# A change to a kernel

A Trainium2 kernel in Tile for eight cores. Each change is traced through the code before it is run; then its result is given, and at the end why.

## The inputs

From the reference program:

~~~python
kernel_name = 'mk_adaln_d1_jaxref_r8_25ebad'
~~~

The reference program's inputs, by name, type and shape, before any split over the cores:

~~~text
L0_attn_hidden_states: bfloat16 [8, 256, 256]
L0_attn_Wq: bfloat16 [256, 256]
L0_attn_Wk: bfloat16 [64, 256]
L0_attn_Wv: bfloat16 [64, 256]
L0_attn_Wo: bfloat16 [256, 256]
L0_ffn_gate_w: bfloat16 [16, 256]
L0_ffn_expert_bias: bfloat16 [16]
L0_ffn_w1: bfloat16 [16, 256, 176]
L0_ffn_w2: bfloat16 [16, 176, 256]
L0_ffn_w3: bfloat16 [16, 256, 176]
L0_ffn_sw1: bfloat16 [256, 352]
L0_ffn_sw2: bfloat16 [352, 256]
L0_ffn_sw3: bfloat16 [256, 352]
L0_c: bfloat16 [8, 256]
L0_wmod: bfloat16 [256, 1536]
~~~

## The kernel

This version passes the check below.

~~~python
import numpy as np
import ml_dtypes
import concourse.bass as bass
from concourse import mybir
from concourse.libnrt import PhysicalAddress, get_dma_mask_from_physical, logical_to_physical_core_id
BF = mybir.dt.bfloat16
F32 = mybir.dt.float32
AF = mybir.ActivationFunctionType
OP = mybir.AluOpType
AX = mybir.AxisListType
EIGHT = ("core_a", "core_b", "hbm")
def input_shard_spec():
    return {
        "L0_attn_hidden_states": (EIGHT, None, None),
        "L0_c": (EIGHT, None),
    }
def _rope_tables():
    inv = (1.0 / np.float32(1000000.0) ** (np.arange(0, 32, 2, dtype=np.float32) / np.float32(32))).astype(np.float32)
    fr = np.arange(256, dtype=np.float32)[:, None] * inv[None, :]
    cos = np.concatenate([np.cos(fr), np.cos(fr)], 1)
    sin = np.concatenate([-np.sin(fr), np.sin(fr)], 1)
    t = np.stack([cos, sin], 1).astype(np.float32)
    return np.ascontiguousarray(t.reshape(2, 128, 2, 32).transpose(1, 0, 2, 3).reshape(128, 128)).astype(ml_dtypes.bfloat16)
NEG = -30000.0
C_ID, C_MA, C_MB, C_B20, C_B21, C_L, C_F = range(7)
def _consts():
    c = np.zeros((128, 7, 128), np.float32)
    c[:, C_ID] = np.eye(128)
    r = np.arange(128) % 64
    w = np.arange(128)
    c[:, C_MA] = np.where(w[None] <= r[:, None], 0.0, NEG)
    c[:, C_MB] = np.where((w[None] >= r[:, None] + 1) & (w[None] <= r[:, None] + 64), 0.0, NEG)
    t = np.arange(128)
    b20 = np.zeros((128, 128))
    b20[t[64:], t[64:] - 64] = 1
    b20[:64, 0] = 1
    b21 = np.zeros((128, 128))
    b21[t[:64], t[:64] + 64] = 1
    b21[64:, 0] = 1
    c[:, C_B20] = b20
    c[:, C_B21] = b21
    c[:, C_L, 127] = 1
    c[:, C_F, 0] = 1
    return c.reshape(128, 7 * 128).astype(ml_dtypes.bfloat16)
def kernel(tc, ins, outs):
    nc = tc.nc
    out = outs[0]
    x_d = ins["L0_attn_hidden_states"]
    c_d = ins["L0_c"]
    V, S, G, T, SP = nc.vector, nc.scalar, nc.gpsimd, nc.tensor, nc.sync
    const_d = nc.inline_tensor(_consts(), name="k_consts")
    rope_d = nc.inline_tensor(_rope_tables(), name="k_rope")
    with tc.sbuf_pool(name="sb", bufs=1) as sb, tc.psum_pool(name="ps", bufs=1) as pp:
        def bank(n, shape, dt=F32, name="bank"):
            return pp.tile(shape, dt, tag=f"b{n}", name=name)
        def t(shape, dt, name):
            return sb.tile(shape, dt, name=name, tag=name)
        with tc.manual_schedule(engines={ET.PE, ET.Activation, ET.DVE, ET.Pool, ET.SP}):
            _body(tc, nc, ins, out, t, bank, sb, const_d, rope_d)
ET = mybir.EngineType
def _body(tc, nc, ins, out, t, bank, sb, const_d, rope_d):
    x_d = ins["L0_attn_hidden_states"]
    c_d = ins["L0_c"]
    V, S, G, T, SP = nc.vector, nc.scalar, nc.gpsimd, nc.tensor, nc.sync
    S.preload_act_table_set("exp_and_others")
    cT = t([128, 2], BF, "cT")
    G.dma_start(out=cT[:], in_=c_d[0].rearrange("(p j) -> p j", p=128))
    x = t([128, 2, 256], BF, "x")
    SP.dma_start(out=x[:], in_=x_d[0].rearrange("(t p) f -> p t f", p=128))
    wq = t([128, 2, 256], BF, "wq")
    S.dma_start(out=wq[:], in_=ins["L0_attn_Wq"][:, :].rearrange("(t p) f -> p t f", p=128))
    wmod = t([128, 2, 1536], BF, "wmod")
    wmod_v = ins["L0_wmod"][:, :].rearrange("(p j) f -> p j f", p=128)
    SP.dma_start(out=wmod[:, :, 0:512], in_=wmod_v[:, :, 0:512])
    wkv = t([128, 256], BF, "wkv")
    S.dma_start(out=wkv[0:64, :], in_=ins["L0_attn_Wk"][:, :])
    SP.dma_start(out=wkv[64:128, :], in_=ins["L0_attn_Wv"][:, :])
    rope = t([128, 2, 2, 32], BF, "rope")
    SP.dma_start(out=rope[:], in_=rope_d[:, :].rearrange("p (a b c) -> p a b c", a=2, b=2))
    idt = t([128, 128], BF, "idt")
    idn = idt[:]
    G.memset(idn, 0.0)
    G.affine_select(out=idn, in_=idn, compare_op=OP.not_equal, fill=1.0, base=0, pattern=[[-1, 128]], channel_multiplier=1)
    cen = t([128, 128], BF, "cen")
    G.tensor_copy(cen[:], idn)
    for p0 in (64, 96):
        G.tensor_scalar(cen[p0:p0 + 32, p0:p0 + 32], idt[p0:p0 + 32, p0:p0 + 32], -1.0 / 32, None, OP.add)
    con = t([128, 7, 128], BF, "con")
    SP.dma_start(out=con[:], in_=const_d[:, :].rearrange("p (a b) -> p a b", a=7))
    SP.dma_start(out=wmod[:, :, 512:1536], in_=wmod_v[:, :, 512:1536])
    wo = t([128, 2, 256], BF, "wo")
    SP.dma_start(out=wo[:], in_=ins["L0_attn_Wo"][:, :].rearrange("(t p) f -> p t f", p=128))
    gw = t([16, 256], BF, "gw")
    SP.dma_start(out=gw[:], in_=ins["L0_ffn_gate_w"][:, :])
    eb = t([128, 16], BF, "eb")
    SP.dma_start(out=eb[:], in_=ins["L0_ffn_expert_bias"][:].unsqueeze(0).to_broadcast([128, 16]))
    sw13 = t([128, 2, 2, 352], BF, "sw13")
    SP.dma_start(out=sw13[:, 0], in_=ins["L0_ffn_sw1"][:, :].rearrange("(j p) f -> p j f", p=128))
    SP.dma_start(out=sw13[:, 1], in_=ins["L0_ffn_sw3"][:, :].rearrange("(j p) f -> p j f", p=128))
    w13 = t([128, 2, 2, 16, 176], BF, "w13")
    for m, nm_ in ((0, "L0_ffn_w1"), (1, "L0_ffn_w3")):
        v = ins[nm_][:, :, :].rearrange("e (j p) i -> j p e i", p=128)
        for j in range(2):
            SP.dma_start(out=w13[:, m, j], in_=v[j])
    sw2 = t([128, 3, 256], BF, "sw2")
    SP.dma_start(out=sw2[:, 0:2], in_=ins["L0_ffn_sw2"][0:256, :].rearrange("(t p) d -> p t d", p=128))
    SP.dma_start(out=sw2[0:96, 2], in_=ins["L0_ffn_sw2"][256:352, :])
    w2 = t([128, 22, 256], BF, "w2")
    w2v = ins["L0_ffn_w2"][:, :, :].rearrange("e i d -> (e i) d").rearrange("(p t) d -> p t d", p=128)
    SP.dma_start(out=w2[:], in_=w2v)
    vn = t([128, 2, 2, 33], BF, "vn")
    G.memset(vn[:, :, :, 32:33], 1.0)
    g3 = t([128, 25, 256], BF, "g3")
    G.memset(g3[96:128, 24], 0.0)
    cmp = t([128, 2, 4, 4], F32, "cmp")
    G.memset(cmp[:], 0.0)
    mhalf = t([128, 1], F32, "mhalf")
    G.memset(mhalf[:], -0.5)
    st = t([128, 2, 6], F32, "st")
    mv = t([128, 2, 2], F32, "mv")
    ve = t([128, 2], F32, "ve")
    rs = t([128, 2], F32, "rs")
    std = t([128, 2], BF, "std")
    xc = t([128, 2, 256], BF, "xc")
    th = t([128, 2], F32, "th")
    S.activation(th[:], cT[:], AF.Tanh, scale=0.5)
    ch = t([128, 2], F32, "ch")
    scf = t([128, 2], F32, "scf")
    sc = t([128, 3, 2], BF, "sc")
    res = t([128, 2, 2], F32, "res")
    for tt in range(2):
        V.bn_stats(st[:, tt], x[:, tt])
    G.tensor_scalar(ch[:], cT[:], 0.5, None, OP.mult)
    V.scalar_tensor_tensor(scf[:], th[:], 1.0, ch[:], OP.add, OP.mult)
    for tt in range(2):
        V.bn_aggr(mv[:, tt], st[:, tt])
    V.tensor_copy(sc[:, 0], scf[:])
    for tt in range(2):
        V.tensor_scalar(xc[:, tt], x[:, tt], mv[:, tt, 0:1], None, OP.subtract)
    G.tensor_scalar(ve[:], mv[:, :, 1], 1e-5, None, OP.add)
    G.tensor_tensor(rs[:], ve[:], mhalf[:, 0:1].to_broadcast([128, 2]), OP.pow)
    G.tensor_tensor(std[:], ve[:], rs[:], OP.mult)
    G.tensor_tensor(res[:, 0], scf[:], sc[:, 0], OP.subtract)
    G.tensor_copy(sc[:, 1], res[:, 0])
    G.tensor_tensor(res[:, 1], res[:, 0], sc[:, 1], OP.subtract)
    G.tensor_copy(sc[:, 2], res[:, 1])
    scb = t([128, 3, 2, 128], BF, "scb")
    G.tensor_copy(scb[:], sc[:].unsqueeze(3).to_broadcast([128, 3, 2, 128]))
    wqkvT = t([128, 2, 384], BF, "wqkvT")
    wps = bank(1, [128, 2, 256], BF, name="wT_ps")
    wps2 = bank(6, [128, 2, 128], name="wT2_ps")
    for j in range(2):
        for ot in range(2):
            T.transpose(wps[:, j, ot * 128:(ot + 1) * 128], wq[:, ot, j * 128:(j + 1) * 128], idn)
    S.copy(wqkvT[:, :, 0:256], wps[:])
    hps = []
    def xtrans(tt):
        ps = [bank(n, [128, 128], BF, name="hT_ps") for n in ((2, 7), (3, 5))[tt]]
        hps.append(ps)
        for j in range(2):
            T.transpose(ps[j][:], xc[:, tt, j * 128:(j + 1) * 128], idn)
    mps = bank(0, [128, 512], name="mod_ps")
    for n in (2, 3, 0, 1):
        for k in range(2):
            T.matmul(mps[:, n:n + 1], wmod[:, k, n * 128:(n + 1) * 128], sc[:, 0, k:k + 1], start=(k == 0), stop=(k == 1))
    xtrans(0)
    for j in range(2):
        T.matmul(wps2[:, j], wkv[:, j * 128:(j + 1) * 128], cen[:], start=True, stop=True)
    S.copy(wqkvT[:, :, 256:384], wps2[:])
    xtrans(1)
    sab = t([128, 2], BF, "sab")
    ca1 = t([128, 2], F32, "ca1")
    V.tensor_scalar(ca1[:], mps[:, 2:4], 1.0, None, OP.add)
    V.tensor_copy(sab[:], mps[:, 0:2])
    hT = t([128, 2, 256], BF, "hT")
    for tt in range(2):
        S.activation(hT[:, 1, tt * 128:(tt + 1) * 128], hps[tt][1][:], AF.Identity, scale=ca1[:, 1:2])
        V.tensor_scalar(hT[:, 0, tt * 128:(tt + 1) * 128], hps[tt][0][:], ca1[:, 0:1], None, OP.mult)
    bps = bank(1, [1, 384], name="bias_ps")
    for j in range(2):
        T.matmul(bps[:], sab[:, j:j + 1], wqkvT[:, j], start=(j == 0), stop=(j == 1))
    biasr = t([1, 384], BF, "biasr")
    V.tensor_copy(biasr[:], bps[:])
    qps = []
    for tt in range(2):
        qp = bank(4 + tt, [128, 384], name="qkv_ps")
        qps.append(qp)
        for j in range(2):
            T.matmul(qp[:], hT[:, j, tt * 128:(tt + 1) * 128], wqkvT[:, j], start=(j == 0), stop=False)
        if tt == 0:
            for z in range(2):
                T.matmul(mps[0:1, 128 + z * 128: 256 + z * 128], std[:, z:z + 1], idn, start=True, stop=True, skip_group_check=True)
            stdr = t([1, 256], BF, "stdr")
            S.copy(stdr[:], mps[0:1, 128:384])
    for tt in range(2):
        T.matmul(qps[tt][:], stdr[:, tt * 128:(tt + 1) * 128], biasr[:], start=False, stop=True)
    m23 = bank(6, [128, 10], name="mod2_ps")
    m2 = m23[:, 0:6].rearrange("p (j n) -> p j n", j=2)
    m3 = m23[:, 6:10]
    for j in range(2):
        for k in range(2):
            T.matmul(m2[:, j], wmod[:, k, 512 + j * 128: 512 + (j + 1) * 128], sc[:, :, k], start=(k == 0), stop=(k == 1))
    gas = t([128, 2], F32, "gas")
    gaf = t([128, 2], F32, "gaf")
    gb = t([128, 256], F32, "gb")
    def floor_mag(eng, dst, g, shape, name):
        for f in floor_steps(eng, dst, g, shape, name):
            f()
    def floor_steps(eng, dst, g, shape, name):
        ab = t(shape, F32, name + "_ab")
        sn = t(shape, F32, name + "_sn")
        return [
            lambda: eng.tensor_scalar(ab[:], g[:], 0.25, -0.25, OP.max, OP.add),
            lambda: eng.tensor_scalar(sn[:], g[:], -0.25, None, OP.min),
            lambda: eng.tensor_tensor(ab[:], ab[:], sn[:], OP.add),
            lambda: eng.tensor_scalar(sn[:], g[:], 0.0, 0.5, OP.is_ge, OP.mult),
            lambda: eng.tensor_tensor(dst[:], ab[:], sn[:], OP.add),
        ]
    sps = []
    for i in range(4):
        sp = bank(i, [128, 4, 128], name="s_ps")
        sps.append(sp)
        T.matmul(sp[:, 1:4], idn, con[:, C_MB].unsqueeze(1).to_broadcast([128, 3, 128]), start=True, stop=False, skip_group_check=True)
        T.matmul(sp[:, 0], idn, con[:, C_MA], start=False, stop=False, skip_group_check=True)
    gb_ps = bank(7, [128, 256], name="gb_ps")
    for n in range(6):
        T.matmul(gb_ps[:], scb[:, n // 2, n % 2], wmod[:, n % 2, 1280:1536], start=(n == 0), stop=(n == 5))
    for n in range(4):
        for k in range(2):
            base = 768 + n * 128
            T.matmul(m3[:, n:n + 1], wmod[:, k, base: base + 128], sc[:, 0, k:k + 1], start=(k == 0), stop=(k == 1))
    qf = t([128, 2, 12, 32], BF, "qf")
    sq = t([128, 2, 12, 32], F32, "sq")
    for tt in range(2):
        S.activation(qf[:, tt].rearrange("p h d -> p (h d)"), qps[tt][:], AF.Identity, scale=rs[:, tt:tt + 1])
    for tt in range(2):
        S.activation(sq[:, tt].rearrange("p h d -> p (h d)"), qps[tt][:], AF.Square, scale=rs[:, tt:tt + 1])
    gb0 = t([128, 256], F32, "gb0")
    S.preload_act_table_set("sqrt_and_others")
    S.copy(gb0[:], gb_ps[:])
    ra = t([128, 2, 10, 32], BF, "ra")
    rb = t([128, 2, 10, 32], BF, "rb")
    rr = t([128, 2, 10, 32], BF, "rr")
    s1 = t([128, 2, 10], F32, "s1")
    s2 = t([128, 2, 12], F32, "s2")
    mq = t([128, 2, 12], F32, "mq")
    G.memset(mq[:], 0.0)
    eps6 = t([128, 1], F32, "eps6")
    G.memset(eps6[:], 1e-6)
    sdq = t([128, 2, 12], F32, "sdq")
    var = t([128, 2, 12], F32, "var")
    rq = t([128, 2, 12], F32, "rq")
    nb = t([128, 2, 2], F32, "nb")
    qs = t([128, 2, 4, 128], BF, "qs")
    qkT = t([128, 4, 256], BF, "qkT")
    dga = t([128, 2, 128], BF, "dga")
    def rope_mul(eng, tt, a, e):
        n = e - a
        eng.tensor_tensor(ra[:, tt, a:e], qf[:, tt, a:e], rope[:, tt, 0].unsqueeze(1).to_broadcast([128, n, 32]), OP.mult)
        for z in range(2):
            eng.tensor_tensor(rb[:, tt, a:e, z * 16:(z + 1) * 16], qf[:, tt, a:e, (1 - z) * 16:(2 - z) * 16],
                              rope[:, tt, 1, z * 16:(z + 1) * 16].unsqueeze(1).to_broadcast([128, n, 16]), OP.mult)
    def rope_add(eng, tt, a, e):
        eng.tensor_tensor(rr[:, tt, a:e], ra[:, tt, a:e], rb[:, tt, a:e], OP.add)
    def stats(tt):
        V.tensor_reduce(s2[:, tt], sq[:, tt], AX.X, OP.add)
        V.tensor_reduce(s1[:, tt], rr[:, tt], AX.X, OP.add)
    def stats2(tt):
        V.scalar_tensor_tensor(mq[:, tt, 0:10], s1[:, tt], 1.0 / 1024, s1[:, tt], OP.mult, OP.mult)
    def stats3(tt):
        V.scalar_tensor_tensor(var[:, tt], s2[:, tt], 1.0 / 32, mq[:, tt], OP.mult, OP.subtract)
        S.activation(sdq[:, tt], var[:, tt], AF.Sqrt, bias=eps6[:])
    def stats4(tt):
        V.reciprocal(rq[:, tt], sdq[:, tt])
        G.tensor_tensor(nb[:, tt], s1[:, tt, 8:10], rq[:, tt, 8:10], OP.mult)
        G.tensor_scalar(nb[:, tt], nb[:, tt], -1.0 / 32, None, OP.mult)
        G.tensor_tensor(vn[:, tt, :, 0:32], qf[:, tt, 10:12], rq[:, tt, 10:12].unsqueeze(2).to_broadcast([128, 2, 32]), OP.mult)
    def qnorm(tt):
        V.tensor_tensor(qs[:, tt, 0:2].rearrange("p a (h d) -> p (a h) d", d=32), rr[:, tt, 0:8],
                        rq[:, tt, 0:8].unsqueeze(2).to_broadcast([128, 8, 32]), OP.mult)
    def knorm(tt):
        for a in range(2):
            V.tensor_scalar(qs[:, tt, 2 + a].rearrange("p (r d) -> p r d", d=32), rr[:, tt, 8 + a].unsqueeze(1).to_broadcast([128, 4, 32]),
                            rq[:, tt, 8 + a:9 + a], nb[:, tt, a:a + 1], OP.mult, OP.add)
    qTp = {}
    def qktrans(tt):
        qTp[tt] = bank(4 + tt, [128, 4, 128], BF, name="qkT_ps")
        for a in range(4):
            T.transpose(qTp[tt][:, a], qs[:, tt, a], idn)
    def qkcopy(tt):
        V.tensor_copy(qkT[:, :, tt * 128:(tt + 1) * 128], qTp[tt][:])
    woT = t([128, 2, 256], BF, "woT")
    vw_ps = bank(7, [128, 4, 66], name="vw_ps")
    B = {(0, 0): C_ID, (0, 1): C_L, (1, 0): C_ID, (1, 1): C_F, (2, 0): C_B20, (2, 1): C_B21, (3, 0): C_F, (3, 1): C_ID}
    vw = t([128, 4, 66], BF, "vw")
    def emit_vw():
        for b in range(4):
            for tt in range(2):
                T.matmul(vw_ps[:, b], con[:, B[b, tt]], vn[:, tt].rearrange("p h d -> p (h d)"), start=(tt == 0), stop=(tt == 1))
        S.copy(vw[:], vw_ps[:])
    scl = 256.0 / (np.sqrt(32.0) * 30.0)
    x2 = t([128, 2, 256], F32, "x2")
    st2 = t([128, 2, 6], F32, "st2")
    mv2 = t([128, 2, 2], F32, "mv2")
    rs2 = t([128, 2], F32, "rs2")
    sd2 = t([128, 2], F32, "sd2")
    eps5 = t([128, 1], F32, "eps5")
    G.memset(eps5[:], 1e-5)
    xh2 = t([128, 2, 2, 128], BF, "xh2")
    h2T = t([128, 2, 256], BF, "h2T")
    attT = t([128, 2, 256], BF, "attT")
    on = t([128, 4, 4, 32], BF, "on")
    ths, mxs, tms, prs, pTps, pTs, ops = ({} for _ in range(7))
    def scores(u):
        hf, i = divmod(u, 4)
        for b in (2 * hf, 2 * hf + 1):
            k0 = (0, 0, 64, 128)[b]
            for hh in range(2):
                T.matmul(sps[i][hh * 64:(hh + 1) * 64, b], qkT[32 * i:32 * i + 32, hh, 64 * b:64 * b + 64],
                         qkT[32 * i:32 * i + 32, 2 + hh, k0:k0 + 128], start=False, stop=True, skip_group_check=True,
                         tile_position=(32 * i, 64 * hh))
    def tanh(u):
        hf, i = divmod(u, 4)
        ths[u] = t([128, 2, 128], F32, f"th{u}")
        S.activation(ths[u][:], sps[i][:, 2 * hf:2 * hf + 2], AF.Tanh, scale=float(scl))
    def vmax(u):
        mxs[u] = t([128, 2], F32, f"mx{u}")
        V.tensor_reduce(mxs[u][:], ths[u][:], AX.X, OP.max)
    def vsub(u, eng=V):
        tms[u] = t([128, 2, 128], F32, f"tm{u}")
        eng.tensor_tensor(tms[u][:], ths[u][:], mxs[u][:].unsqueeze(2).to_broadcast([128, 2, 128]), OP.subtract)
    def exp(u):
        prs[u] = t([128, 2, 128], BF, f"pr{u}")
        S.activation(prs[u][:], tms[u][:], AF.Exp, scale=30.0)
    def ptrans(u):
        pTps[u] = bank(4 + u % 2, [128, 2, 128], BF, name="pT_ps")
        for b in range(2):
            T.transpose(pTps[u][:, b], prs[u][:, b], idn)
    def pcopy(u):
        pTs[u] = t([128, 2, 128], BF, f"pT{u}")
        S.copy(pTs[u][:], pTps[u][:])
    def pv(u):
        hf, i = divmod(u, 4)
        ops[u] = bank(6 + u % 2, [128, 2, 33], name="o_ps")
        for b in range(2):
            for hh in range(2):
                T.matmul(ops[u][hh * 64:(hh + 1) * 64, b], pTs[u][:, b, hh * 64:(hh + 1) * 64], vw[:, 2 * hf + b, 33 * hh:33 * hh + 33],
                         start=True, stop=True, tile_position=(0, 64 * hh))
    rcs = {}
    def orecip(u):
        rcs[u] = t([128, 2], F32, f"rc{u}")
        V.reciprocal(rcs[u][:], ops[u][:, :, 32])
    def omul(u):
        hf, i = divmod(u, 4)
        V.tensor_tensor(on[:, 2 * hf:2 * hf + 2, i], ops[u][:, :, 0:32], rcs[u][:].unsqueeze(2).to_broadcast([128, 2, 32]), OP.mult)
    def post1(tt):
        otp = bank(tt, [128, 2, 128], BF, name="oT_ps")
        for b in range(2):
            T.transpose(otp[:, b], on[:, 2 * tt + b].rearrange("p i d -> p (i d)"), idn)
        V.tensor_copy(attT[:, :, tt * 128:(tt + 1) * 128].rearrange("p h (b r) -> p b h r", b=2), otp[:].rearrange("p b (h r) -> p b h r", h=2))
    xps = []
    for tt in range(2):
        xps.append(None)
    def post2a(tt):
        xps[tt] = bank(2 + tt, [128, 256], name="wo_ps")
        T.matmul(xps[tt][:], idn, x[:, tt], start=True, stop=False)
    def post2(tt):
        for j in range(2):
            T.matmul(xps[tt][:], attT[:, j, tt * 128:(tt + 1) * 128], woT[:, j], start=False, stop=(j == 1))
        V.bn_stats(st2[:, tt], xps[tt][:])
        V.bn_aggr(mv2[:, tt], st2[:, tt])
    def post2b(tt):
        S.activation(sd2[:, tt:tt + 1], mv2[:, tt, 1:2], AF.Sqrt, bias=eps5[:])
        V.reciprocal(rs2[:, tt:tt + 1], sd2[:, tt:tt + 1])
    def post3a(tt):
        V.tensor_scalar(xh2[:, tt].rearrange("p j q -> p (j q)"), xps[tt][:], mv2[:, tt, 0:1], rs2[:, tt:tt + 1], OP.subtract, OP.mult)
    def post3b(tt):
        ps = [bank(((0, 1), (4, 5))[tt][j], [128, 128], BF, name="h2T_ps") for j in range(2)]
        for j in range(2):
            T.transpose(ps[j][:], xh2[:, tt, j], idn)
        V.tensor_scalar(h2T[:, 0, tt * 128:(tt + 1) * 128], ps[0][:], cb1[:, 0:1], sb_[:, 0:1], OP.mult, OP.add)
        S.activation(h2T[:, 1, tt * 128:(tt + 1) * 128], ps[1][:], AF.Identity, bias=sb_[:, 1:2], scale=cb1[:, 1:2])
    wz = t([128, 512], BF, "wz")
    G.memset(wz[:], 0.0)
    def warm(n):
        ps = bank(7, [128, 512], name="warm_ps")
        for _ in range(n):
            T.matmul(ps[:], wz[:, 0:128], wz[:], start=True, stop=True)
    rope_mul(V, 0, 0, 8)
    rope_mul(G, 0, 8, 10)
    rope_add(V, 0, 0, 8)
    rope_add(G, 0, 8, 10)
    sb_ = t([128, 2], F32, "sb_")
    cb1 = t([128, 2], F32, "cb1")
    V.tensor_reduce(gas[:], m2, AX.X, OP.add)
    V.tensor_copy(sb_[:], m3[:, 0:2])
    V.tensor_scalar(cb1[:], m3[:, 2:4], 1.0, None, OP.add)
    stats(0)
    rope_mul(G, 1, 8, 10)
    rope_add(G, 1, 8, 10)
    G.tensor_tensor(ra[:, 1, 0:8], qf[:, 1, 0:8], rope[:, 1, 0].unsqueeze(1).to_broadcast([128, 8, 32]), OP.mult)
    stats2(0)
    V.tensor_tensor(rb[:, 1, 0:8, 0:16], qf[:, 1, 0:8, 16:32], rope[:, 1, 1, 0:16].unsqueeze(1).to_broadcast([128, 8, 16]), OP.mult)
    stats3(0)
    V.tensor_tensor(rb[:, 1, 0:8, 16:32], qf[:, 1, 0:8, 0:16], rope[:, 1, 1, 16:32].unsqueeze(1).to_broadcast([128, 8, 16]), OP.mult)
    V.tensor_reduce(s2[:, 1], sq[:, 1], AX.X, OP.add)
    rope_add(V, 1, 0, 8)
    stats4(0)
    V.tensor_reduce(s1[:, 1], rr[:, 1], AX.X, OP.add)
    stats2(1)
    qnorm(0)
    stats3(1)
    S.preload_act_table_set("exp_and_others")
    knorm(0)
    qktrans(0)
    gps = bank(6, [128, 2, 16], BF, name="gT_ps")
    for j in range(2):
        T.transpose(gps[:, j], gw[:, j * 128:(j + 1) * 128], idn[0:16, 0:16])
    gT = t([128, 2, 16], BF, "gT")
    S.copy(gT[:], gps[:])
    stats4(1)
    qkcopy(0)
    for u in range(4):
        scores(u)
    qnorm(1)
    knorm(1)
    qktrans(1)
    tanh(0)
    tanh(1)
    vmax(0)
    vmax(1)
    vsub(0)
    emit_vw()
    qkcopy(1)
    exp(0)
    vsub(1)
    floor_mag(G, gaf, gas, [128, 2], "ga")
    for hb in range(2):
        G.tensor_scalar(dga[:, hb], idn, gaf[:, hb:hb + 1], None, OP.mult)
    gbs = floor_steps(G, gb, gb0, [128, 256], "gb")
    wops = []
    def wo_trans():
        wops.append(bank(7, [128, 2, 256], name="woT_ps"))
        for j in range(2):
            for hb in range(2):
                T.matmul(wops[0][:, j, hb * 128:(hb + 1) * 128], wo[:, hb, j * 128:(j + 1) * 128], dga[:, hb], start=True, stop=True)
        S.copy(woT[:], wops[0][:])
    for k in range(2, 11):
        if k < 8:
            tanh(k)
        if k - 1 < 8:
            exp(k - 1)
        if k - 2 < 8:
            ptrans(k - 2)
            pcopy(k - 2)
        if k < 8:
            vmax(k)
        if 0 <= k - 3 < 8:
            pv(k - 3)
            orecip(k - 3)
        if k < 8:
            vsub(k, G if k in (2, 4, 6) else V)
            if k in (2, 4, 6):
                for _ in range(2):
                    if gbs:
                        gbs.pop(0)()
        if 0 <= k - 3 < 8:
            omul(k - 3)
        if 4 <= k + 2 < 8:
            scores(k + 2)
        if k == 4:
            wo_trans()
        if k == 7:
            post1(0)
        if k == 8:
            post2a(0)
            post2(0)
    while gbs:
        gbs.pop(0)()
    S.preload_act_table_set("sqrt_and_others")
    post2a(1)
    post1(1)
    post2b(0)
    post3a(0)
    post2(1)
    post3b(0)
    post2b(1)
    S.preload_act_table_set("silu_and_others")
    post3a(1)
    warm(4)
    post3b(1)
    warm(1)
    order = [22, 23, 24] + list(range(22))
    pairs = [order[i:i + 2] for i in range(0, 25, 2)]
    NP = len(pairs)
    def lhs(m, j, ft):
        if ft < 22:
            return w13[:, m, j].rearrange("p e (q t) -> p (e q) t", t=22)[:, :, ft]
        lo = (ft - 22) * 128
        return sw13[:, m, j, lo:min(lo + 128, 352)]
    cwB = t([128, 256], BF, "cwB")
    ph = {}
    def gemm1(p):
        a, b = bank(2 * (p % 3), [128, 2, 256], name="h1_ps"), bank(2 * (p % 3) + 1, [128, 2, 256], name="h3_ps")
        ph[p] = (a, b)
        for m in range(2):
            for q, ft in enumerate(pairs[p]):
                M = 96 if ft == 24 else 128
                for j in range(2):
                    T.matmul(ph[p][m][0:M, q], lhs(m, j, ft), h2T[:, j], start=(j == 0), stop=(j == 1))
    sls, h3s = {}, {}
    def act1(p):
        n = len(pairs[p])
        sls[p] = sb.tile([128, 2, 256], BF, name="sl", tag="sl", bufs=6)
        h3s[p] = sb.tile([128, 2, 256], BF, name="h3s", tag="h3s", bufs=6)
        a, b = ph[p]
        for (M, q0, q1) in segs(p):
            S.activation(sls[p][0:M, q0:q1], a[0:M, q0:q1], AF.Silu)
        for (M, q0, q1) in segs(p):
            S.copy(h3s[p][0:M, q0:q1], b[0:M, q0:q1])
    def segs(p):
        if 24 in pairs[p]:
            return [(96 if ft == 24 else 128, q, q + 1) for q, ft in enumerate(pairs[p])]
        return [(128, 0, len(pairs[p]))]
    def prod(p):
        for (M, q0, q1) in segs(p):
            f0 = pairs[p][q0]
            V.tensor_tensor(g3[0:M, f0:f0 + q1 - q0], sls[p][0:M, q0:q1], h3s[p][0:M, q0:q1], OP.mult)
    def cwmul(p):
        for q, ft in enumerate(pairs[p]):
            if ft < 22:
                V.tensor_tensor(g3[:, ft], g3[:, ft], cwB[:], OP.mult)
    yps = [None, None]
    cnt = [0, 0]
    def gemm2(p, tt):
        if yps[tt] is None:
            yps[tt] = bank(6 + tt, [128, 256], name="y_ps")
        for ft in pairs[p]:
            M = 96 if ft == 24 else 128
            rhs = w2[:, ft] if ft < 22 else sw2[0:M, ft - 22]
            T.matmul(yps[tt][:], g3[0:M, ft, tt * 128:(tt + 1) * 128], rhs, start=(cnt[tt] == 0), stop=(cnt[tt] == 24))
            cnt[tt] += 1
    every = [[t([128, 3 + g, 256], BF, f"every{tt}{g}") for g in range(2)] for tt in range(2)]
    for pair in every:
        for e in pair:
            G.memset(e[:], 0.0)
    for n in range(3):
        M = 96 if n == 2 else 128
        G.tensor_tensor(sw2[0:M, n], sw2[0:M, n], gb[0:M], OP.mult)
    for n in range(22):
        G.tensor_tensor(w2[:, n], w2[:, n], gb[:], OP.mult)
    lg = bank(6, [128, 2, 16], name="lg_ps")
    for tt in range(2):
        for j in range(2):
            T.matmul(lg[:, tt], h2T[:, j, tt * 128:(tt + 1) * 128], gT[:, j], start=(j == 0), stop=(j == 1))
    tg = t([128, 2, 16], F32, "tg")
    S.activation(tg[:], lg[:], AF.Tanh, scale=0.5)
    for tt in range(2):
        S.copy(x2[:, tt], xps[tt][:])
    for p in range(4):
        gemm1(p)
        act1(p)
    sg = t([128, 2, 16], F32, "sg")
    V.tensor_scalar(sg[:], tg[:], 0.5, 0.5, OP.mult, OP.add)
    sbi = t([128, 2, 16], F32, "sbi")
    V.tensor_tensor(sbi[:], sg[:], eb[:].unsqueeze(1).to_broadcast([128, 2, 16]), OP.add)
    gs = t([128, 2, 4], F32, "gs")
    V.tensor_reduce(gs[:], sbi[:].rearrange("p t (g e) -> p t g e", g=4), AX.X, OP.max)
    for g in range(4):
        if g > 0:
            V.tensor_tensor(cmp[:, :, g, 0:g], gs[:, :, 0:g], gs[:, :, g:g + 1].to_broadcast([128, 2, g]), OP.is_ge)
        if g < 3:
            V.tensor_tensor(cmp[:, :, g, g + 1:4], gs[:, :, g + 1:4], gs[:, :, g:g + 1].to_broadcast([128, 2, 3 - g]), OP.is_gt)
    rk = t([128, 2, 4], F32, "rk")
    V.tensor_reduce(rk[:], cmp[:], AX.X, OP.add)
    ng = t([128, 2, 4], F32, "ng")
    V.tensor_scalar(ng[:], rk[:], 1.5, -1e30, OP.is_ge, OP.mult)
    ms = t([128, 2, 16], F32, "ms")
    V.tensor_tensor(ms[:].rearrange("p t (g e) -> p t g e", g=4), sbi[:].rearrange("p t (g e) -> p t g e", g=4),
                    ng[:].unsqueeze(3).to_broadcast([128, 2, 4, 4]), OP.add)
    m8 = t([128, 2, 8], F32, "m8")
    sel = t([128, 2, 16], F32, "sel")
    for tt in range(2):
        V.max(m8[:, tt], ms[:, tt])
        V.tensor_scalar(sel[:, tt], ms[:, tt], m8[:, tt, 3:4], None, OP.is_ge)
    wu = t([128, 2, 16], F32, "wu")
    V.tensor_tensor(wu[:], sel[:], sg[:], OP.mult)
    ws = t([128, 2], F32, "ws")
    V.tensor_reduce(ws[:], wu[:], AX.X, OP.add)
    wr = t([128, 2], F32, "wr")
    V.reciprocal(wr[:], ws[:])
    cwx = t([128, 2, 16, 8], BF, "cwx")
    for tt in range(2):
        V.tensor_scalar(cwx[:, tt], wu[:, tt].unsqueeze(2).to_broadcast([128, 16, 8]), wr[:, tt:tt + 1], None, OP.mult)
    cw_ps = bank(7, [128, 256], name="cw_ps")
    for tt in range(2):
        T.matmul(cw_ps[:, tt * 128:(tt + 1) * 128], cwx[:, tt].rearrange("p e r -> p (e r)"), idn, start=True, stop=True)
    prod(0)
    V.tensor_copy(cwB[:], cw_ps[:])
    for p in range(4, NP):
        gemm1(p)
        act1(p)
        if p >= 5:
            gemm2(p - 5, 0)
        prod(p - 3)
        cwmul(p - 3)
    for p in range(NP - 3, NP):
        prod(p)
        cwmul(p)
    for p in range(NP - 5, NP):
        gemm2(p, 0)
    with tc.collective(replica_groups=[list(range(8))], shared_outs=[e[:] for pair in every for e in pair], sems=4) as cc:
        for tt in range(2):
            if tt == 1:
                for p in range(NP):
                    gemm2(p, 1)
            mine = t([128, 256], BF, f"mine{tt}")
            V.tensor_tensor(mine[:], yps[tt][:], x2[:, tt], OP.add)
            rows = out[:, tt * 128:(tt + 1) * 128, :].rearrange("r p f -> p r f")
            SP.dma_start(out=rows[:, 0], in_=mine[:])
            for arm in tc.SwitchCoreId([ET.Pool]):
                rank = arm.logical % 8
                base = arm.logical - rank
                phys = [logical_to_physical_core_id(base + r, arm.node_id_4) for r in range(8)]
                masks = [get_dma_mask_from_physical(p, phys[0]) for p in phys]
                to = PhysicalAddress.from_phys(phys[0])
                if rank:
                    g, slot = (0, rank - 1) if rank < 4 else (1, rank - 4)
                    cc.remote_dma(every[tt][g][:, slot], mine[:], remote_sem=cc.sems[2 * tt + g], pid=to.pnc, routing_id=to.rid,
                                  dma_engine_mask=masks[rank])
                else:
                    if tt == 0:
                        cc.wait_entry_barrier(synchronizes=[])
                    for g, (lo, hi) in enumerate(((1, 4), (4, 8))):
                        cc.wait_inc(cc.sems[2 * tt + g], sum(bin(m).count("1") for m in masks[lo:hi]), acquire=[every[tt][g][:]])
            for g, (lo, hi) in enumerate(((1, 4), (4, 8))):
                SP.dma_start(out=rows[:, lo:hi], in_=every[tt][g][:])
~~~

## The check

Each version is built for the chip and then run in the instruction-level simulator with its race detector on. The run must end, and the outputs must be finite and agree with the reference within bounds. A version can fail by a data race, a semaphore race, a deadlock, NaN or inf, wrong values, a read of memory that it has not written, or a refusal by the build. The simulator fills memory that was never written with NaN and refuses most reads of bytes that still belong to an earlier tile. Tile gives a tile its slot at its first write; tiles of one tag take their slots in the order in which the code first writes them, while other ready work may be reordered; a deadlock over slots is found when the kernel is built. The race detector takes semaphore waits and drains, with what follows from them, as order. Queue order serves between TensorE's matmuls and transposes, except in the row-tile case below; on another engine it does not order a compute instruction's write after an earlier compute instruction's read, whatever the distance. It also counts as data races, when nothing orders them, two engines on one PSUM bank and 32-partition quadrant, reads included; two matmuls from different row tiles of one tiling mode into one bank and quadrant; and two Pool instructions in which different Q7 cores both read or both write the same 16 partitions, the cores being counted from each operand's start partition. A wait on an engine's compute instruction covers its earlier compute instructions. Most reads of SBUF or PSUM bytes last written under another tensor's name are refused, padding included.

## Change 1, to the kernel above

~~~diff
--- before.py
+++ after.py
@@ -65,6 +65,8 @@
     S.preload_act_table_set("exp_and_others")
     cT = t([128, 2], BF, "cT")
     G.dma_start(out=cT[:], in_=c_d[0].rearrange("(p j) -> p j", p=128))
+    wz = t([128, 512], BF, "wz")
+    V.memset(wz[:], 0.0)
     x = t([128, 2, 256], BF, "x")
     SP.dma_start(out=x[:], in_=x_d[0].rearrange("(t p) f -> p t f", p=128))
     wq = t([128, 2, 256], BF, "wq")
@@ -109,11 +111,8 @@
     w2v = ins["L0_ffn_w2"][:, :, :].rearrange("e i d -> (e i) d").rearrange("(p t) d -> p t d", p=128)
     SP.dma_start(out=w2[:], in_=w2v)
     vn = t([128, 2, 2, 33], BF, "vn")
-    G.memset(vn[:, :, :, 32:33], 1.0)
     g3 = t([128, 25, 256], BF, "g3")
-    G.memset(g3[96:128, 24], 0.0)
     cmp = t([128, 2, 4, 4], F32, "cmp")
-    G.memset(cmp[:], 0.0)
     mhalf = t([128, 1], F32, "mhalf")
     G.memset(mhalf[:], -0.5)
     st = t([128, 2, 6], F32, "st")
@@ -130,7 +129,7 @@
     res = t([128, 2, 2], F32, "res")
     for tt in range(2):
         V.bn_stats(st[:, tt], x[:, tt])
-    G.tensor_scalar(ch[:], cT[:], 0.5, None, OP.mult)
+    V.tensor_scalar(ch[:], cT[:], 0.5, None, OP.mult)
     V.scalar_tensor_tensor(scf[:], th[:], 1.0, ch[:], OP.add, OP.mult)
     for tt in range(2):
         V.bn_aggr(mv[:, tt], st[:, tt])
@@ -146,13 +145,20 @@
     G.tensor_copy(sc[:, 2], res[:, 1])
     scb = t([128, 3, 2, 128], BF, "scb")
     G.tensor_copy(scb[:], sc[:].unsqueeze(3).to_broadcast([128, 3, 2, 128]))
+    G.memset(vn[:, :, :, 32:33], 1.0)
     wqkvT = t([128, 2, 384], BF, "wqkvT")
+    warm_ps = bank(3, [128, 512], name="warm_ps")
+    def warm0(n):
+        for _ in range(n):
+            T.matmul(warm_ps[:], wz[:, 0:128], wz[:], start=True, stop=True)
+    warm0(5)
     wps = bank(1, [128, 2, 256], BF, name="wT_ps")
     wps2 = bank(6, [128, 2, 128], name="wT2_ps")
     for j in range(2):
         for ot in range(2):
             T.transpose(wps[:, j, ot * 128:(ot + 1) * 128], wq[:, ot, j * 128:(j + 1) * 128], idn)
     S.copy(wqkvT[:, :, 0:256], wps[:])
+    warm0(1)
     hps = []
     def xtrans(tt):
         ps = [bank(n, [128, 128], BF, name="hT_ps") for n in ((2, 7), (3, 5))[tt]]
@@ -166,7 +172,6 @@
     xtrans(0)
     for j in range(2):
         T.matmul(wps2[:, j], wkv[:, j * 128:(j + 1) * 128], cen[:], start=True, stop=True)
-    S.copy(wqkvT[:, :, 256:384], wps2[:])
     xtrans(1)
     sab = t([128, 2], BF, "sab")
     ca1 = t([128, 2], F32, "ca1")
@@ -176,24 +181,32 @@
     for tt in range(2):
         S.activation(hT[:, 1, tt * 128:(tt + 1) * 128], hps[tt][1][:], AF.Identity, scale=ca1[:, 1:2])
         V.tensor_scalar(hT[:, 0, tt * 128:(tt + 1) * 128], hps[tt][0][:], ca1[:, 0:1], None, OP.mult)
-    bps = bank(1, [1, 384], name="bias_ps")
-    for j in range(2):
-        T.matmul(bps[:], sab[:, j:j + 1], wqkvT[:, j], start=(j == 0), stop=(j == 1))
+        if tt == 0:
+            S.copy(wqkvT[:, :, 256:384], wps2[:])
+    for z in range(2):
+        T.matmul(mps[0:1, 128 + z * 128: 256 + z * 128], std[:, z:z + 1], idn, start=True, stop=True, skip_group_check=True)
+    stdr = t([1, 256], BF, "stdr")
+    S.copy(stdr[:], mps[0:1, 128:384])
+    bps = [bank(1, [1, 256], name="bias_ps"), bank(6, [1, 128], name="bias2_ps")]
     biasr = t([1, 384], BF, "biasr")
-    V.tensor_copy(biasr[:], bps[:])
+    for z, (lo, hi) in enumerate(((0, 256), (256, 384))):
+        for j in range(2):
+            T.matmul(bps[z][:], sab[:, j:j + 1], wqkvT[:, j, lo:hi], start=(j == 0), stop=(j == 1))
+    V.tensor_copy(biasr[:, 0:256], bps[0][:])
+    S.copy(biasr[:, 256:384], bps[1][:])
     qps = []
     for tt in range(2):
-        qp = bank(4 + tt, [128, 384], name="qkv_ps")
-        qps.append(qp)
-        for j in range(2):
-            T.matmul(qp[:], hT[:, j, tt * 128:(tt + 1) * 128], wqkvT[:, j], start=(j == 0), stop=False)
-        if tt == 0:
-            for z in range(2):
-                T.matmul(mps[0:1, 128 + z * 128: 256 + z * 128], std[:, z:z + 1], idn, start=True, stop=True, skip_group_check=True)
-            stdr = t([1, 256], BF, "stdr")
-            S.copy(stdr[:], mps[0:1, 128:384])
-    for tt in range(2):
+        qps.append(bank(4 + tt, [128, 384], name="qkv_ps"))
+    def qkv(tt, j):
+        T.matmul(qps[tt][:], hT[:, j, tt * 128:(tt + 1) * 128], wqkvT[:, j], start=(j == 0), stop=False)
+    def shift(tt):
         T.matmul(qps[tt][:], stdr[:, tt * 128:(tt + 1) * 128], biasr[:], start=False, stop=True)
+    qkv(0, 0)
+    qkv(0, 1)
+    qkv(1, 0)
+    shift(0)
+    qkv(1, 1)
+    shift(1)
     m23 = bank(6, [128, 10], name="mod2_ps")
     m2 = m23[:, 0:6].rearrange("p (j n) -> p j n", j=2)
     m3 = m23[:, 6:10]
@@ -233,7 +246,6 @@
     sq = t([128, 2, 12, 32], F32, "sq")
     for tt in range(2):
         S.activation(qf[:, tt].rearrange("p h d -> p (h d)"), qps[tt][:], AF.Identity, scale=rs[:, tt:tt + 1])
-    for tt in range(2):
         S.activation(sq[:, tt].rearrange("p h d -> p (h d)"), qps[tt][:], AF.Square, scale=rs[:, tt:tt + 1])
     gb0 = t([128, 256], F32, "gb0")
     S.preload_act_table_set("sqrt_and_others")
@@ -305,7 +317,6 @@
     rs2 = t([128, 2], F32, "rs2")
     sd2 = t([128, 2], F32, "sd2")
     eps5 = t([128, 1], F32, "eps5")
-    G.memset(eps5[:], 1e-5)
     xh2 = t([128, 2, 2, 128], BF, "xh2")
     h2T = t([128, 2, 256], BF, "h2T")
     attT = t([128, 2, 256], BF, "attT")
@@ -369,9 +380,6 @@
             T.matmul(xps[tt][:], attT[:, j, tt * 128:(tt + 1) * 128], woT[:, j], start=False, stop=(j == 1))
         V.bn_stats(st2[:, tt], xps[tt][:])
         V.bn_aggr(mv2[:, tt], st2[:, tt])
-    def post2b(tt):
-        S.activation(sd2[:, tt:tt + 1], mv2[:, tt, 1:2], AF.Sqrt, bias=eps5[:])
-        V.reciprocal(rs2[:, tt:tt + 1], sd2[:, tt:tt + 1])
     def post3a(tt):
         V.tensor_scalar(xh2[:, tt].rearrange("p j q -> p (j q)"), xps[tt][:], mv2[:, tt, 0:1], rs2[:, tt:tt + 1], OP.subtract, OP.mult)
     def post3b(tt):
@@ -379,9 +387,10 @@
         for j in range(2):
             T.transpose(ps[j][:], xh2[:, tt, j], idn)
         V.tensor_scalar(h2T[:, 0, tt * 128:(tt + 1) * 128], ps[0][:], cb1[:, 0:1], sb_[:, 0:1], OP.mult, OP.add)
-        S.activation(h2T[:, 1, tt * 128:(tt + 1) * 128], ps[1][:], AF.Identity, bias=sb_[:, 1:2], scale=cb1[:, 1:2])
-    wz = t([128, 512], BF, "wz")
-    G.memset(wz[:], 0.0)
+        if tt == 0:
+            V.tensor_scalar(h2T[:, 1, tt * 128:(tt + 1) * 128], ps[1][:], cb1[:, 1:2], sb_[:, 1:2], OP.mult, OP.add)
+        else:
+            S.activation(h2T[:, 1, tt * 128:(tt + 1) * 128], ps[1][:], AF.Identity, bias=sb_[:, 1:2], scale=cb1[:, 1:2])
     def warm(n):
         ps = bank(7, [128, 512], name="warm_ps")
         for _ in range(n):
@@ -390,11 +399,6 @@
     rope_mul(G, 0, 8, 10)
     rope_add(V, 0, 0, 8)
     rope_add(G, 0, 8, 10)
-    sb_ = t([128, 2], F32, "sb_")
-    cb1 = t([128, 2], F32, "cb1")
-    V.tensor_reduce(gas[:], m2, AX.X, OP.add)
-    V.tensor_copy(sb_[:], m3[:, 0:2])
-    V.tensor_scalar(cb1[:], m3[:, 2:4], 1.0, None, OP.add)
     stats(0)
     rope_mul(G, 1, 8, 10)
     rope_add(G, 1, 8, 10)
@@ -413,13 +417,13 @@
     S.preload_act_table_set("exp_and_others")
     knorm(0)
     qktrans(0)
-    gps = bank(6, [128, 2, 16], BF, name="gT_ps")
-    for j in range(2):
-        T.transpose(gps[:, j], gw[:, j * 128:(j + 1) * 128], idn[0:16, 0:16])
-    gT = t([128, 2, 16], BF, "gT")
-    S.copy(gT[:], gps[:])
     stats4(1)
     qkcopy(0)
+    sb_ = t([128, 2], F32, "sb_")
+    cb1 = t([128, 2], F32, "cb1")
+    V.tensor_reduce(gas[:], m2, AX.X, OP.add)
+    V.tensor_copy(sb_[:], m3[:, 0:2])
+    V.tensor_scalar(cb1[:], m3[:, 2:4], 1.0, None, OP.add)
     for u in range(4):
         scores(u)
     qnorm(1)
@@ -437,14 +441,16 @@
     floor_mag(G, gaf, gas, [128, 2], "ga")
     for hb in range(2):
         G.tensor_scalar(dga[:, hb], idn, gaf[:, hb:hb + 1], None, OP.mult)
+    G.memset(eps5[:], 1e-5)
+    G.memset(g3[96:128, 24], 0.0)
+    G.memset(cmp[:], 0.0)
     gbs = floor_steps(G, gb, gb0, [128, 256], "gb")
     wops = []
     def wo_trans():
-        wops.append(bank(7, [128, 2, 256], name="woT_ps"))
+        wops.append(bank(1, [128, 2, 256], name="woT_ps"))
         for j in range(2):
             for hb in range(2):
                 T.matmul(wops[0][:, j, hb * 128:(hb + 1) * 128], wo[:, hb, j * 128:(j + 1) * 128], dga[:, hb], start=True, stop=True)
-        S.copy(woT[:], wops[0][:])
     for k in range(2, 11):
         if k < 8:
             tanh(k)
@@ -468,26 +474,33 @@
             omul(k - 3)
         if 4 <= k + 2 < 8:
             scores(k + 2)
-        if k == 4:
+        if k == 6:
             wo_trans()
         if k == 7:
+            S.copy(woT[:], wops[0][:])
             post1(0)
         if k == 8:
             post2a(0)
             post2(0)
+            gps = bank(3, [128, 2, 16], BF, name="gT_ps")
+            for j in range(2):
+                T.transpose(gps[:, j], gw[:, j * 128:(j + 1) * 128], idn[0:16, 0:16])
+            gT = t([128, 2, 16], BF, "gT")
+            V.tensor_copy(gT[:], gps[:])
+        if k == 9:
+            S.preload_act_table_set("sqrt_and_others")
     while gbs:
         gbs.pop(0)()
-    S.preload_act_table_set("sqrt_and_others")
     post2a(1)
     post1(1)
-    post2b(0)
+    post2(1)
+    S.activation(sd2[:], mv2[:, :, 1], AF.Sqrt, bias=eps5[:])
+    S.preload_act_table_set("silu_and_others")
+    V.reciprocal(rs2[:], sd2[:])
     post3a(0)
-    post2(1)
+    post3a(1)
     post3b(0)
-    post2b(1)
-    S.preload_act_table_set("silu_and_others")
-    post3a(1)
-    warm(4)
+    warm(3)
     post3b(1)
     warm(1)
     order = [22, 23, 24] + list(range(22))
@@ -593,26 +606,34 @@
     for tt in range(2):
         V.tensor_scalar(cwx[:, tt], wu[:, tt].unsqueeze(2).to_broadcast([128, 16, 8]), wr[:, tt:tt + 1], None, OP.mult)
     cw_ps = bank(7, [128, 256], name="cw_ps")
-    for tt in range(2):
-        T.matmul(cw_ps[:, tt * 128:(tt + 1) * 128], cwx[:, tt].rearrange("p e r -> p (e r)"), idn, start=True, stop=True)
     prod(0)
+    prod(1)
     V.tensor_copy(cwB[:], cw_ps[:])
+    cwmul(1)
     for p in range(4, NP):
         gemm1(p)
         act1(p)
+        if p == 4:
+            for tt in range(2):
+                T.matmul(cw_ps[:, tt * 128:(tt + 1) * 128], cwx[:, tt].rearrange("p e r -> p (e r)"), idn, start=True, stop=True)
         if p >= 5:
             gemm2(p - 5, 0)
-        prod(p - 3)
-        cwmul(p - 3)
+        if p >= 5:
+            prod(p - 3)
+            cwmul(p - 3)
     for p in range(NP - 3, NP):
         prod(p)
         cwmul(p)
-    for p in range(NP - 5, NP):
+    for p in range(NP - 5, NP - 2):
         gemm2(p, 0)
+    gemm2(0, 1)
+    gemm2(NP - 2, 0)
+    gemm2(1, 1)
+    gemm2(NP - 1, 0)
     with tc.collective(replica_groups=[list(range(8))], shared_outs=[e[:] for pair in every for e in pair], sems=4) as cc:
         for tt in range(2):
             if tt == 1:
-                for p in range(NP):
+                for p in range(2, NP):
                     gemm2(p, 1)
             mine = t([128, 256], BF, f"mine{tt}")
             V.tensor_tensor(mine[:], yps[tt][:], x2[:, tt], OP.add)
~~~

### Trace

1. The hunks in order.
   - `wz` and its memset move to the top, on Vector.
   - The memsets of `vn`, `g3`, `cmp` and `eps5` leave their places and are issued later on Pool.
   - `ch` moves from Pool to Vector.
   - `warm0` is added with `warm_ps` in bank 3.
   - The copy of `wps2` (bank 6) moves into the `hT` loop.
   - The `std` rows, bias and qkv are reordered. `bps` splits into banks 1 and 6.
   - `sq` and `qf` interleave. `post2b` is replaced by one Sqrt over both halves. `post3b(0)` uses Vector for both halves.
   - `gas`, `sb_` and `cb1` (bank 6 reads) move after `qkcopy(0)`. `gps` moves from bank 6 to bank 3, at k = 8.
   - `wo_trans` moves to bank 1 at k = 6, with its copy at k = 7. The sqrt table preload moves to k = 9.
   - The `cw_ps` matmuls move into the loop at p = 4. `prod(1)` and `cwmul(1)` move ahead of the loop.
   - `gemm2(0, 1)` and `gemm2(1, 1)` move before the collective.

2. Early buffers. `V.memset(wz[:], 0.0)` precedes `warm0(5)`, so `wz` is written before it is read. `warm_ps` is [128, 512] fp32, exactly one bank. Bank 3 is next taken by `xtrans(1)`, whose write is on PE after `warm0(1)`. TensorE writes land in issue order by the Trainium skill's PSUM page, so this closes.

3. Moved memsets, each against its first reader.
   - `vn[:, :, :, 32:33]` is set before `emit_vw`.
   - `eps5` is set after `dga` on Pool, and its reader is now the Sqrt after `post2(1)`.
   - `cmp` is set before its diagonal is reduced into `rk`.
   - `g3[96:128, 24]` is outside what `gemm2` reads, since M = 96 for ft 24.
   All four are written first in code order.

4. Bias. `bps[0]` in bank 1 follows the read of `wps` by `S.copy(wqkvT[:, :, 0:256], wps[:])`. `bps[1]` in bank 6 follows the `wps2` copy, issued inside the loop at tt = 0. Both column ranges of `biasr` are written: 0:256 on Vector and 256:384 on Scalar. `shift(0)` reads `stdr` and `biasr` after those lines.
   Is the accumulation kept whole? qps[0] gets qkv(0,0) with start, then qkv(0,1), then shift(0) with stop. qps[1] in bank 5 gets qkv(1,0), qkv(1,1), shift(1). The groups lie in separate banks, so neither start clears the other's bits. Bank 5 held `hps[1][1]`, read by the Scalar activation before the first qkv write in code order.

5. Bank 6 afterwards. `m23` follows the reader of `bps[1]`. Its readers now come after `qkcopy(0)`. The next bank 6 tile is `ops[0]`, written by `pv(0)` at k = 3, after those reads. Could a cycle arise? The Vector reads wait only for the `m2` and `m3` matmuls, issued much earlier on PE, so no cycle arises. `floor_mag` reads `gas` later still.

6. Bank 1 for `woT_ps`. `sps[1]` is last written by `scores(5)` at k = 3 and last read by `tanh(5)` at k = 5. `wo_trans` at k = 6 follows both. Its copy at k = 7 precedes `post2(0)` at k = 8, and `post1(1)` takes bank 1 afterwards. Bank 3: `tanh(7)` at k = 7 precedes `gps` at k = 8, and `V.tensor_copy(gT[:], gps[:])` precedes `post2a(1)`. These close.

7. Activation sets. The last Exp is `exp(7)` at k = 8, and the sqrt preload comes at k = 9. The single Sqrt reads `mv2[:, :, 1]` after `post2(1)` has filled both halves. The silu preload follows it. `rs2` is full before `post3a(0)`.

8. Order of `post3b`. Banks 0 and 1 last held `otp` of post1, copied to `attT` before. Banks 4 and 5 held `pT_ps`, read by `pcopy`. `post3b(0)` on Vector uses [128,1] scalars `cb1` and `sb_` in fp32, with one PSUM tensor input each. This is legal.

9. The router weights. After the change the code order is:
   - `cw_ps = bank(7, [128, 256], name="cw_ps")`
   - `prod(0)`, `prod(1)`
   - `V.tensor_copy(cwB[:], cw_ps[:])`
   - `cwmul(1)`
   - loop p = 4: `gemm1(4)`, `act1(4)`, then `T.matmul(cw_ps[:, tt * 128:(tt + 1) * 128], cwx[:, tt]...`.
   Who writes `cw_ps` before the copy? The deleted pair of matmuls were its only earlier writers. The remaining pair is traced after the copy. Dependencies are taken from the access history in code order, so the copy has no write to wait for. The matmul becomes a later write over a read.

10. What is in bank 7 at that point? Earlier users of tag b7 include `hT_ps`, `gb_ps`, `vw_ps`, odd `ops` and then `warm_ps`, last written by `warm(1)`. So those 2 KiB hold bytes written under `warm_ps`, and `cw_ps` has not had a first write. The copy reads them under the name `cw_ps`. Most reads of bytes last written under another tensor's name are refused.
    If the read were let through, `cwB` would be the zeros of the warm-up product. `cwB` is written only once, so `cwmul(1)` and every later `cwmul` would drop the routed experts. That outcome would come behind the refusal.

11. Could the copy instead hang for want of a slot? A slot comes at first write, and the first write, at p = 4, stands after the copy in the dependency order. If the builder held the read until an allocation, the two would wait on each other. The printed lines do not show such a hold, so the read of foreign bytes stays the direct consequence.

12. The rest of the loop. For p = 4 neither `prod` nor `gemm2` runs. p = 5 gives `prod(2)` and `gemm2(0, 0)`; p = 12 gives `prod(9)` and `gemm2(7, 0)`. The tail gives prod 10 to 12, then gemm2 8 to 10, 11 and 12. Each half reaches 25 matmuls: tt = 1 takes pairs 0 and 1 early and 2 to 12 later. `yps[1]` in bank 7 is first written after `cw_ps`. The `sl` tag with six buffers needs `prod(p - 6)`, which is ahead of `act1(p)`. Nothing else fails.

13. Weighing. Steps 2 to 8 and 12 close. Step 9 is a read before any write of its tile, present on every schedule because the code order itself has it. The forecast is a refused read of `cw_ps`, with a slot deadlock at the build as the lesser possibility.

Verdict before the run: it reads memory that it has not written, or goes out of bounds (chance of passing: 3 in 100).

### Result

The version read memory that it had not written, or went out of bounds.

~~~text
concourse.bass_interp.WorkerFailure: Worker process crashed during simulation: 1 (exit code 1), 2 (exit code 1), 3 (exit code 1), 4 (exit code 1), 5 (exit code 1), 6 (exit code 1), 7 (exit code 1), 8 (exit code 1)
Worker 1 raised RuntimeError: Attempt to read data for psum tensor cw_ps_798 (id: 59) accessed memory that's potentially conflicting with
- warm_ps_662 (line 55, id: 49)
(The other workers' errors are in this exception's `raised`, and on stderr.)
~~~

## Trying a fix

Steps 9 and 10 found this: the message names `cw_ps_798` as read over `warm_ps_662`, in bank 7. The copy into `cwB` and `cwmul(1)`, which needs it, must follow both `cw_ps` matmuls, so they join them under `p == 4`.

~~~diff
--- before.py
+++ after.py
@@ -609,6 +609,4 @@
     prod(0)
     prod(1)
-    V.tensor_copy(cwB[:], cw_ps[:])
-    cwmul(1)
     for p in range(4, NP):
         gemm1(p)
@@ -617,4 +615,6 @@
             for tt in range(2):
                 T.matmul(cw_ps[:, tt * 128:(tt + 1) * 128], cwx[:, tt].rearrange("p e r -> p (e r)"), idn, start=True, stop=True)
+            V.tensor_copy(cwB[:], cw_ps[:])
+            cwmul(1)
         if p >= 5:
             gemm2(p - 5, 0)
~~~

The two matmuls fill all 256 columns of `cw_ps` before the copy, and `cwB` exists before any `cwmul`. Vector keeps its order, while `gemm1(4)` and `act1(4)` need no Vector work behind the copy, so no wait cycle forms. `yps[1]` takes bank 7 only after the copy. The remaining risk is a fault in the many other moved lines that the refused read hid; their bank users and counts appear to close. Chance of passing: 88 in 100.

The patched version passed the check.

The run confirms that the build, the race check and the values hold with the copy and `cwmul(1)` below the matmuls; the patched version was not run on a chip. It cures the fault: `cwB` now receives the router weights. No wait is added beyond what the data needs. Of the change's moves only that of `cwmul(1)` ahead of the loop is taken back: it runs in trip 4 again, as before the change. No other printed place needs mending, since `cwB` has only this one writer.

## Why change 1 failed

The check's text decides it: most reads of bytes last written under another tensor's name are refused, and the message shows that this one was. Before the change, the pair of `cw_ps` matmuls stood ahead of `prod(0)` and of the copy, so the tile had its slot and its data before Vector read it.

A chip would be harmed too (not run). By the code, the copy would pick up what the bank held, likely the zero product of `wz`, and the later matmuls could not correct `cwB`.

The trace in hindsight. Step 9 decided it, by asking who writes `cw_ps` before the copy, and step 10 named the tile whose bytes the message then reported.

The pair counts recount correctly: 13 pairs, 25 matmuls per half, with pairs 0 and 1 early for tt = 1.

The result settles step 11's doubt: the build gave a program and the read was refused, with no slot deadlock.

To carry over. When a producer is moved to a later place in the code, look up every reader of what it writes and confirm that each still follows it in code order, above all where the tile's tag reuses a bank that an earlier tile filled.
